# A change to a kernel

A Trainium2 kernel in raw Bass. Each change is traced through the code before it is run; then its result is given, and at the end why.

## The inputs

From the reference program:

~~~python
kernel_name = 'mk_flamingo_gated_d2_seqx_r8_68eb39'
~~~

The reference program's inputs, by name, type and shape:

~~~text
x: float32 [16, 256, 128]
ctx_1024: float32 [16, 1601, 128]
mask_BxS2_bf1: bool [16, 1601]
mask_Bx1xSxS2_ik1: int32 [16, 1, 256, 1601]
g_xattn: float32 [2]
g_ffn: float32 [2]
L0_xattn_Wq: float32 [128, 128]
L0_xattn_bq: float32 [128]
L0_xattn_Wk: float32 [128, 128]
L0_xattn_bk: float32 [128]
L0_xattn_Wv: float32 [128, 128]
L0_xattn_bv: float32 [128]
L0_xattn_Wo: float32 [128, 128]
L0_xattn_bo: float32 [128]
L0_ffn_W_fc: float32 [512, 128]
L0_ffn_ln_w: float32 [512]
L0_ffn_ln_b: float32 [512]
L0_ffn_W_proj: float32 [128, 512]
L1_xattn_Wq: float32 [128, 128]
L1_xattn_Wk: float32 [128, 128]
L1_xattn_Wv: float32 [128, 128]
L1_xattn_Wo: float32 [128, 128]
L1_xattn_bo: float32 [128]
L1_ffn_router_w: float32 [128, 8]
L1_ffn_w1: float32 [8, 128, 256]
L1_ffn_w3: float32 [8, 128, 256]
L1_ffn_w2: float32 [8, 256, 128]
~~~

## The kernel

This version passes the check below. Parts that the changes do not touch are left out, as marked.

~~~python
from contextlib import ExitStack
import concourse.bass as bass
from concourse import mybir
from concourse.alu_op_type import AluOpType as ALU
B, S, D = 16, 256, 128
S2 = 1601
H, DH = 16, 8
P = 128
QT = S // P
KT = -(-S2 // P)
S2P = KT * P
NT = B * QT
FF = 512
NE, FE = 8, 256
HP = H // 2
# ... lines 16 to 18 left out
ROWS_OF_HEADS = 2 * DH
MAX_ROW = NPROD * ROWS_OF_HEADS
BIAS_ROW = MAX_ROW + 6
SCALE = float(DH) ** -0.5
# ... lines 23 to 30 left out
ACT = mybir.ActivationFunctionType
AX = mybir.AxisListType
GROUPS = HP // 2
UNITS = GROUPS * KT * 2
HALF = UNITS // 2
KW = (401, 400, 400, 400)
KO = (0, 401, 801, 1201)
CHUNKS = HP * 2 * QT * 4
# ... lines 39 to 45 stand in the diff
def unit(u):
    g, r = divmod(u, 2 * KT)
    return g, r // 2, 2 * g + r % 2, r % 2
AT_EPI = (6, 9)
AT_MAX_B = 12
AT_EPI_T = 18
AT_EPI_W = 21
# ... lines 53 to 63 stand in the diff
        if x_in is not None:
            dve.wait_ge(x_in, 16)
        for t in range(NT):
            nc.vector.bn_stats(bn[:, t, :], x[:, QT + t, :])
        dve.drain()
        for t in range(NT):
            nc.vector.bn_aggr(mv[:, t, :], bn[:, t, :])
        dve.drain()
        nc.vector.tensor_scalar(ve[:], mv[:, :, 1], LN_EPS, None, ALU.add).then_inc(ve_ready, 1)
        dve.wait_ge(rstd_ready, 1)
    def on_gpsimd(pool):
# ... lines 75 to 77 left out
        nc.gpsimd.tensor_tensor(rstd[:], ve[:], minus_half[:], ALU.pow).then_inc(rstd_ready, 1)
    return on_vector, on_gpsimd
def attention(nc, layer, x, stats, ident, ident_bf, head_of, row_of, d, scratch):
    first = layer == 0
    with ExitStack() as ctx:
        def sb(name, shape, dt):
            return ctx.enter_context(nc.sbuf_tensor(f"a{layer}_{name}", shape, dt))
        def pb(name, shape, dt=F32):
            return ctx.enter_context(nc.psum_tensor(f"a{layer}_{name}", shape, dt))
        def sem(name):
            return ctx.enter_context(nc.semaphore(f"a{layer}_{name}"))
        bn, mv, ve, rstd, minus_half = stats
        kx = sb("kx", [P, 2, HP, S2P], BF16)
        qx = sb("qx", [P, 2, HP, 2, S], BF16)
        vx = sb("vx", [P, 2, KT, H, DH + 1], F32)
# ... lines 93 to 96 left out
        qf = sb("qf", [P, 2, S], F32)
        qr = sb("qr", [P, 2, S], F32)
        qparts = sb("qparts", [P, 3, 2, S], BF16)
        probs = sb("probs", [P, NPB, 2 * S], F32)
        outT = sb("outT", [P, GROUPS, S], F32)
        attn = sb("attn", [P, QT, D], F32)
        attnT = sb("attnT", [P, S], F32)
        rsum = sb("rsum", [P, QT, H], F32)
        step = sb("step", [P, QT, D], F32)
        xn = sb("xn", [P, QT, D], F32)
        xnT = sb("xnT", [P, S], F32)
        mx = sb("mx", [P, QT, HP, 2, 4], F32)
        nm = sb("nm", [P, QT, HP // 2, 2], F32)
        nr = sb("nr", [P, QT, HP // 2, 2], F32)
        nparts = sb("nparts", [P, QT, HP // 2, 2, 3], BF16)
# ... lines 112 to 117 left out
        tgate = sb("tgate", [P, 1], F32)
# ... lines 119 to 123 left out
            keep = sb("keep", [P, S2], BF16)
            all_keep = sb("all_keep", [B, S2], U8)
            ones_kept = sb("ones_kept", [B, S2], BF16)
            bias = sb("bias", [B + 1, S2P], BF16)
        else:
            mask_in = sb("mask_in", [P, QT, S2], I32)
            mbias = sb("mbias", [P, 2, QT, S2], BF16)
            mbiasT = sb("mbiasT", [P, 2, KT, S], BF16)
# ... lines 132 to 138 stand in the diff
        x_in = sem("x_in")
        zeroed = sem("zeroed")
        zeros_kept = sem("zeros_kept")
        bias_ready = sem("bias_ready")
        ready = sem("ready")
        ve_ready, rstd_ready = sem("ve_ready"), sem("rstd_ready")
        scores_ready = sem("scores_ready")
        probs_ready = sem("probs_ready")
# ... lines 147 to 154 left out
        group_copied = sem("group_copied")
# ... lines 156 to 163 left out
        khi_ready = sem("khi_ready")
        kr_ready = sem("kr_ready")
        kmid_ready = sem("kmid_ready")
        ksplit = sem("ksplit")
        qhi_ready = sem("qhi_ready")
        qr_ready = sem("qr_ready")
        qmid_ready = sem("qmid_ready")
        qsplit = sem("qsplit")
# ... lines 172 to 177 stand in the diff
        NPARTS_DMA = 16 * (2 * NPROD + 2)
        with nc.Block() as block:
            stats_dve, stats_pool = layer_norm_stats(nc, block, x, bn, mv, ve, rstd, minus_half,
                                                     ve_ready, rstd_ready, x_in if first else None)
            @block.sync
            def _(sp):
                n = 0
                if first:
                    sp.dma_start(x[:, QT:, :], d["x"].rearrange("b (t p) c -> p (b t) c", p=P)).then_inc(x_in, 16)
# ... lines 187 to 197 left out
                for par in range(2):
                    sp.dma_start(qscr[par, 3].rearrange("p c q -> (p c) q"), qparts[:, 0].rearrange("p j q -> p (j q)"))\
                      .then_inc(zeros_kept, 16)
                if first:
                    sp.wait_ge(bias_ready, 1)
                    sp.dma_start(bscr, bias[:, :]).then_inc(zeros_kept, 16)
                    sp.dma_start(keepscr, ones_kept[:, :]).then_inc(zeros_kept, 16)
                    sp.wait_ge(zeros_kept, 64)
                else:
                    sp.wait_ge(zeros_kept, 32)
# ... lines 208 to 215 stand in the diff
                nc.vector.memset(qparts[:], 0.0).then_inc(zeroed, 1)
                if first:
                    nc.vector.memset(bias[:], 0.0)
                    dve.drain()
                    nc.vector.memset(bias[:, S2:S2P], PADDED)
                    dve.wait_ge(loaded, 16 * 10)
                    nc.vector.tensor_copy(ones_kept[:, :], all_keep[:, :])
                    nc.vector.tensor_scalar(bias[0:B, 0:S2], all_keep[:, :], -1.0, -MASKED,
                                            ALU.add, ALU.mult)
                    dve.drain()
                    nc.vector.tensor_scalar(bq2[:, :], head_of[:, :], bq[:, 0:1], None, ALU.mult)\
# ... lines 227 to 232 left out
            def _(act):
                act.wait_ge(loaded, 16 * (10 if first else 6))
                nc.scalar.activation(tgate[:, :], gate[:, :], ACT.Tanh)
            @block.gpsimd
            def _(pool):
                nc.gpsimd.memset(qx[:], 0.0)
                nc.gpsimd.memset(vx[:], 0.0)
# ... lines 240 to 242 left out
                nc.gpsimd.memset(vx[:, :, 0:KT - 1, :, DH:DH + 1], 1.0)
                pool.drain()
                nc.gpsimd.memset(vx[0:S2 - (KT - 1) * P, :, KT - 1, :, DH:DH + 1], 1.0)
# ... lines 246 to 254 left out
        def pe_body(par, exp, mx_on, prep, vals, epi):
            nxt = 1 - par
# ... lines 257 to 261 left out
            def qk(u):
                g, t, p, _ = unit(u)
                out = scores[u % NSB][:, :]
                mm = nc.tensor.matmul(out, kx[:, par, p, t * P:(t + 1) * P], qx[:, par, p, :, :],
                                      start=True, stop=first)
                if not first:
                    mm = nc.tensor.matmul(out, ident_bf[:, :],
                                          mbiasT[:, par, t:t + 1, :].broadcast_to([P, 2, S]),
                                          start=False, stop=True)
                mm.then_inc(scores_ready, 1)
            def values(u, of=par):
                g, t, p, a = unit(u)
                if t == 0 and a == 0:
                    if g == 0:
                        pe.wait_ge(group_copied, GROUPS - 1)
                    if g >= 2:
# ... lines 278 to 284 stand in the diff
                        mm.then_inc(half_done, 1)
                mm.then_inc(probs_used if u < UNITS - LAG else tail_used, 1)
            def chunk(n):
                p, j, qt, c = n // 16, n // 8 % 2, n // 4 % 2, n % 4
                if n == 0:
                    pe.wait_ge(parts_in[0], NPARTS_DMA)
                    pe.sem_inc(parts_in[0], -NPARTS_DMA)
                if n == CHUNKS // 2:
                    pe.wait_ge(parts_in[1], NPARTS_DMA)
                    pe.sem_inc(parts_in[1], -NPARTS_DMA)
                if n >= NRB:
                    pe.wait_ge(rowmax_read, n - NRB + 1)
                nc.tensor.matmul(rowmax[n % NRB][:, 0:KW[c]], qx[:, nxt, p, j, qt * P:(qt + 1) * P],
                                 kx[:, nxt, p, KO[c]:KO[c] + KW[c]], start=True, stop=True)\
                    .then_inc(rowmax_ready, 1)
                if not exp and n in (1, CHUNKS // 2 + 1):
                    pe.drain().then_inc(half_done, 1)
            def put_maxima(par_of, half, waits):
                pe.wait_ge(nparts_ready, waits)
                shared_free()
                for p in range(HP // 2):
                    for qt in range(QT):
                        o = (p * QT + qt) * P
                        mm = nc.tensor.transpose(shared_bf[0:6, o:o + P],
                                                 nparts[:, qt, p, :, :], ident_bf[:, :])
                mm.then_inc(shared_act, 1)
            nmax = [0]
            for u in range(UNITS):
                if epi and u < LAG:
# ... lines 314 to 316 left out
                if exp and u >= LAG:
                    pe.wait_ge(probs_ready, u - LAG + 1)
                if exp:
                    qk(u)
                if mx_on:
                    for n in chunks_at(u, 0):
                        chunk(n)
                if epi and u < LAG:
                    values(UNITS - LAG + u, nxt)
                if exp and u >= LAG:
                    values(u - LAG)
                if mx_on:
                    for n in chunks_at(u, 1):
                        chunk(n)
                if epi and u == AT_EPI[0]:
                    pe.wait_ge(group_copied, GROUPS)
                    pe.sem_inc(group_copied, -GROUPS)
                if epi and u in AT_EPI:
                    qt = AT_EPI.index(u)
                    shared_free()
                    for g in range(GROUPS):
                        mm = nc.tensor.transpose(shared[:, g * P:(g + 1) * P],
                                                 outT[:, g, qt * P:(qt + 1) * P], ident[:, :])
                    mm.then_inc(shared_dve, 1)
                if exp and u == AT_MAX_B:
                    nmax[0] += 1
                    put_maxima(par, 1, nmax[0])
                if epi and u == AT_EPI_T:
                    pe.wait_ge(attn_ready, 1)
                    shared_free()
                    for qt in range(QT):
                        mm = nc.tensor.transpose(shared[:, qt * P:(qt + 1) * P], attn[:, qt, :], ident[:, :])
                    mm.then_inc(shared_act, 1)
                if epi and u == AT_EPI_W:
                    shared_free()
                    for qt in range(QT):
                        mm = nc.tensor.matmul(shared[:, qt * P:(qt + 1) * P],
                                              attnT[:, qt * P:(qt + 1) * P], wo[:, :], start=True, stop=True)
                    mm.then_inc(shared_dve, 1)
                if prep and u == AT_XN:
                    pe.wait_ge(xn_ready, 1)
                    shared_free()
                    for qt in range(QT):
                        mm = nc.tensor.transpose(shared[:, qt * P:(qt + 1) * P], xn[:, qt, :], ident[:, :])
                    mm.then_inc(shared_act, 1)
                if prep and u == AT_Q:
                    shared_free()
                    nc.tensor.matmul(shared[:, 0:S], wq[:, :], xnT[:, :], start=True, stop=True)\
                        .then_inc(shared_act, 1)
                if prep and u in AT_KP:
                    i = AT_KP.index(u)
                    if i == 0:
                        pe.wait_ge(ctx_in[par], 16)
                        pe.sem_inc(ctx_in[par], -16)
                    shared_free()
                    nc.tensor.matmul(shared[:, 0:KW[i]], wk[:, :], ctxT[:, par, KO[i]:KO[i] + KW[i]],
                                     start=True, stop=True).then_inc(shared_act, 1)
                if mx_on and u == AT_MAX_A:
                    nmax[0] += 1
                    put_maxima(nxt, 0, nmax[0])
                if vals and u in AT_V:
                    shared_free()
                    for t in range(*VT[AT_V.index(u)]):
                        w = min(P, S2 - t * P)
                        o = t % 4 * P
                        mm = nc.tensor.matmul(shared[0:w, o:o + D], ctxT[:, nxt, t * P:t * P + w],
                                              wv[:, :], start=True, stop=True)
                    mm.then_inc(shared_act, 1)
                if vals and not first and u in AT_MASK:
                    shared_free()
                    for t in range(*VT[AT_MASK.index(u)]):
                        w = min(P, S2 - t * P)
                        for qt in range(QT):
                            o = (t % 4 * QT + qt) * P
                            mm = nc.tensor.transpose(shared_bf[0:w, o:o + P],
                                                     mbias[:, nxt, qt, t * P:t * P + w], ident_bf[:, :])
                    mm.then_inc(shared_act, 1)
            if mx_on and not exp:
                pe.drain().then_inc(half_done, 1)
            if exp:
                pe.sem_inc(probs_ready, -(UNITS - LAG))
            if mx_on:
                pe.wait_ge(rowmax_read, CHUNKS)
                pe.sem_inc(rowmax_read, -CHUNKS)
# ... lines 401 to 403 left out
            if nmax[0]:
                pe.sem_inc(nparts_ready, -nmax[0])
            if epi:
                pe.sem_inc(attn_ready, -1)
            if prep:
                pe.sem_inc(xn_ready, -1)
        def act_body(par, exp, mx_on, prep, vals, epi):
            nxt = 1 - par
# ... lines 412 to 415 left out
            def put_maxima(par_of, half, i):
# ... lines 417 to 419 left out
                ins = nc.scalar.activation(
                    qx[MAX_ROW:BIAS_ROW, par_of, 4 * half + 2 * pp:4 * half + 2 * pp + 2, j, :],
                    shared_bf[0:6, 512 * pp:512 * (pp + 1)].rearrange("r (p q) -> r p q", q=S), ACT.Copy,
                    scale=row_of[0:6, j:j + 1])
                if i == 3:
                    ins.then_inc(shared_read, 1)
            def group(g):
                if g < GROUPS - 1:
                    act.wait_ge(probs_used, 2 * KT * (g + 1))
# ... lines 429 to 435 stand in the diff
            for u in range(UNITS):
                if exp:
                    act.wait_ge(scores_ready, u + 1)
                    if u >= NPB:
                        act.wait_ge(probs_used, u - NPB + 1)
                    elif epi and u:
                        act.wait_ge(tail_used, u)
                    nc.scalar.activation(probs[:, u % NPB, :], scores[u % NSB][:, :], ACT.Exp, scale=SCALE)\
                        .then_inc(probs_ready if u < UNITS - LAG else tail_ready, 1)
                if epi and u == NPB - 1:
                    group(GROUPS - 1)
                if exp and u > LAG + 1 and (u - LAG - 1) % (2 * KT) == 2 * KT - 1:
                    group((u - LAG - 1) // (2 * KT))
                if exp and AT_MAX_B <= u < AT_MAX_B + 4:
                    put_maxima(par, 1, u - AT_MAX_B)
                if epi and u == AT_EPI_T:
                    shared_full()
                    nc.scalar.copy(attnT[:, :], shared[:, 0:S]).then_inc(shared_read, 1)
                if prep and u == AT_XN:
                    shared_full()
                    nc.scalar.copy(xnT[:, :], shared[:, 0:S]).then_inc(shared_read, 1)
                if prep and u == AT_Q:
                    shared_full()
                    for j in range(2):
                        ins = nc.scalar.activation(qf[:, j, :], shared[:, 0:S], ACT.Identity,
                                                   scale=head_of[:, j:j + 1], bias=bq2[:, j:j + 1])
                    ins.then_inc(shared_read, 1)
                if prep and u == AT_Q_HI:
# ... lines 464 to 466 left out
                    nc.scalar.copy(qparts[:, 0], qf[:, :, :]).then_inc(qhi_ready, 1)
                if prep and u == AT_Q_MID:
                    act.wait_ge(qr_ready, 1)
                    act.sem_inc(qr_ready, -1)
                    nc.scalar.copy(qparts[:, 1], qr[:, :, :]).then_inc(qmid_ready, 1)
                if prep and u in AT_KP:
                    i = AT_KP.index(u)
# ... lines 474 to 478 left out
                if prep and AT_K_HI <= u < AT_K_HI + 4:
                    i = u - AT_K_HI
# ... lines 481 to 483 left out
                    ins = nc.scalar.copy(kparts[:, 0, KO[i]:KO[i] + KW[i]], kf[:, KO[i]:KO[i] + KW[i]])
                    if i == 3:
                        ins.then_inc(khi_ready, 1)
                if prep and AT_K_MID <= u < AT_K_MID + 4:
                    i = u - AT_K_MID
# ... lines 489 to 491 left out
                    ins = nc.scalar.copy(kparts[:, 1, KO[i]:KO[i] + KW[i]], kr[:, KO[i]:KO[i] + KW[i]])
                    if i == 3:
                        ins.then_inc(kmid_ready, 1)
                if mx_on and AT_MAX_A <= u < AT_MAX_A + 4:
                    put_maxima(nxt, 0, u - AT_MAX_A)
                if vals and u in AT_V:
                    a, b = VT[AT_V.index(u)]
                    w = min(P, S2 - a * P)
                    shared_full()
                    nc.scalar.copy(vx[0:w, nxt, a:b, :, 0:DH],
                                   shared[0:w, 0:(b - a) * D].rearrange("k (t h e) -> k t h e", h=H, e=DH))\
                        .then_inc(shared_read, 1)
                if vals and not first and u in AT_MASK:
                    a, b = VT[AT_MASK.index(u)]
                    w = min(P, S2 - a * P)
                    shared_full()
                    nc.scalar.copy(mbiasT[0:w, nxt, a:b, :],
                                   shared_bf[0:w, 0:(b - a) * S].rearrange("k (t q) -> k t q", q=S))\
                        .then_inc(shared_read, 1)
            if exp:
                act.sem_inc(scores_ready, -UNITS)
            if rounds[0]:
                act.sem_inc(shared_act, -rounds[0])
        def dve_body(par, exp, mx_on, prep, vals, epi, b):
            nxt = 1 - par
            rounds = [0]
# ... lines 518 to 537 stand in the diff
                        p, j, qt, c = n // 16, n // 8 % 2, n // 4 % 2, n % 4
                        dve.wait_ge(rowmax_ready, n + 1)
                        src, dst = rowmax[n % NRB][:, 0:KW[c]], mx[:, qt, p, j, c:c + 1]
                        if first:
                            nc.vector.tensor_reduce(dst, src, AX.X, ALU.max).then_inc(rowmax_read, 1)
                        else:
                            if n == 0:
                                dve.wait_ge(mbias_ready, 1)
                                dve.sem_inc(mbias_ready, -1)
# ... lines 547 to 554 stand in the diff
                    full = shared[:, :].rearrange("q (h e) -> q h e", e=32)
                    nc.vector.reciprocal(rsum[:, qt, :], full[:, :, DH])
                    dve.drain()
                    o = attn[:, qt, :].rearrange("q (h e) -> q h e", e=DH)
                    ins = nc.vector.tensor_tensor(o, full[:, :, 0:DH],
                                                  rsum[:, qt, :].unsqueeze(2).broadcast_to([P, H, DH]), ALU.mult)
                    ins.then_inc(shared_read, 1)
                    dve.drain()
                    if first:
                        ins = nc.vector.tensor_tensor(attn[:, qt, :], attn[:, qt, :], bv[:, :], ALU.add)
                        if qt == 1:
                            ins.then_inc(attn_ready, 1)
# ... lines 567 to 597 stand in the diff
                pool.wait_ge(mbias_free, 1)
                pool.sem_inc(mbias_free, -1)
                for qt in range(QT):
# ... lines 601 to 606 stand in the diff
            pool.wait_ge(qmid_ready, 1)
            pool.sem_inc(qmid_ready, -1)
            nc.gpsimd.tensor_tensor(qparts[:, 2], qr[:, :, :], qparts[:, 1], ALU.subtract).then_inc(qsplit, 1)
            pool.wait_ge(kf_ready, 1)
            pool.sem_inc(kf_ready, -1)
            if first:
                pool.wait_ge(mask_landed, 16)
                pool.sem_inc(mask_landed, -16)
                nc.gpsimd.tensor_tensor(kf[:, :], kf[:, :], keep[:, :], ALU.mult).then_inc(km_ready, 1)
            pool.wait_ge(khi_ready, 1)
            pool.sem_inc(khi_ready, -1)
            if first:
                pool.drain()
            nc.gpsimd.tensor_tensor(kr[:, :], kf[:, :], kparts[:, 0, :], ALU.subtract).then_inc(kr_ready, 1)
            pool.wait_ge(kmid_ready, 1)
            pool.sem_inc(kmid_ready, -1)
            pool.drain()
            nc.gpsimd.tensor_tensor(kparts[:, 2, :], kr[:, :], kparts[:, 1, :], ALU.subtract).then_inc(ksplit, 1)
        def sp_body(par, exp, mx_on, prep, vals, epi, b):
            if prep:
                sp.dma_start(ctxT[:, par, :], d["ctxT"][bass.ds(b + 2, 1)].rearrange("a p k -> p (a k)"))\
                    .then_inc(ctx_in[par], 16)
                if first:
                    sp.dma_start(keep[:, :], keepscr[bass.ds(b + 2, 1), :].broadcast_to([P, S2]))\
                        .then_inc(mask_landed, 16)
                else:
                    sp.dma_start(mask_in[:, :, :], d["mask"][bass.ds(b + 2, 1)]
# ... lines 634 to 636 left out
                sp.dma_start(qscr[par, 0:3].rearrange("s p c q -> (p c) s q"),
# ... lines 638 to 640 left out
                sp.dma_start(kscr[par].rearrange("s p c k -> (p c) s k"), kparts[:, :, :]).then_inc(staged, 16)
# ... lines 642 to 644 left out
            for half in range(2):
                if exp or mx_on:
                    sp.wait_ge(half_done, half + 1)
                if prep:
                    ps = slice(4 * half, 4 * half + 4)
                    for i in range(NPROD):
                        rows = slice(i * ROWS_OF_HEADS, (i + 1) * ROWS_OF_HEADS)
                        sp.dma_start(kx[rows, par, ps, 0:S2], kscr[par, K_PARTS[i], ps].rearrange("p c k -> c p k"))\
                            .then_inc(parts_in[half], 16)
                        sp.dma_start(qx[rows, par, ps].rearrange("c p j q -> c p (j q)"),
                                     qscr[par, Q_PARTS[i], ps].rearrange("p c q -> c p q"))\
                            .then_inc(parts_in[half], 16)
                    sp.dma_start(qx[MAX_ROW:BIAS_ROW, par, ps].rearrange("c p j q -> c p (j q)"),
                                 qscr[par, 3, ps, 0:6].rearrange("p c q -> c p q")).then_inc(parts_in[half], 16)
                    row = bass.ds(b + 2, 1) if first else slice(B, B + 1)
                    sp.dma_start(kx[BIAS_ROW:BIAS_ROW + 1, par, ps, :],
                                 bscr[row, :].unsqueeze(1).broadcast_to([1, 4, S2P]))\
                        .then_inc(parts_in[half], 16)
            if exp:
                sp.sem_inc(half_done, -2)
            elif mx_on:
# ... lines 666 to 668 left out
        before = [(-2, dict(exp=0, mx_on=0, prep=1, vals=0, epi=0)),
                  (-1, dict(exp=0, mx_on=1, prep=1, vals=1, epi=0))]
        steady = dict(exp=1, mx_on=1, prep=1, vals=1, epi=1)
        after = [(B - 2, dict(exp=1, mx_on=1, prep=0, vals=1, epi=1)),
                 (B - 1, dict(exp=1, mx_on=0, prep=0, vals=0, epi=1)),
                 (B, dict(exp=0, mx_on=0, prep=0, vals=0, epi=1))]
        def whole(eng, body, with_batch):
            def one(b, par, flags):
                if with_batch:
                    body(par, b=b, **flags)
                else:
                    body(par, **flags)
            for b, flags in before:
                one(b, b % 2, flags)
            with eng.Fori(0, (B - 2) // 2) as i:
                for par in range(2):
                    one(i * 2 + par, par, steady)
            for b, flags in after:
                one(b, b % 2, flags)
        with nc.Block() as block:
            @block.tensor
            def _(eng):
                nonlocal pe
                pe = eng
                pe.sem_inc(probs_used, UNITS - LAG)
                whole(eng, pe_body, False)
            @block.scalar
            def _(eng):
                nonlocal act
                act = eng
                act.sem_inc(tail_ready, LAG)
                act.sem_inc(group_copied, GROUPS - 1)
                whole(eng, act_body, False)
            @block.vector
            def _(eng):
                nonlocal dve
                dve = eng
                whole(eng, dve_body, True)
            @block.gpsimd
            def _(eng):
# ... lines 709 to 715 stand in the diff
                sp = eng
                sp.sem_inc(parts_free, 1)
                whole(eng, sp_body, True)
                sp.drain()
def ternary_ffn(nc, x, stats, ident, d):
    FC = FF // P
    LANES = 4
    with ExitStack() as ctx:
        def sb(name, shape, dt=F32):
            return ctx.enter_context(nc.sbuf_tensor(f"f0_{name}", shape, dt))
        def sem(name):
            return ctx.enter_context(nc.semaphore(f"f0_{name}"))
        bn, mv, ve, rstd, minus_half = stats
# ... lines 729 to 739 left out
        tgate = sb("tgate", [P, 1])
        xn = sb("xn", [P, LANES, D])
# ... lines 742 to 749 left out
        pa = [ctx.enter_context(nc.psum_tensor(f"f0_pa{i}", [P, 512], F32)) for i in range(LANES)]
        pb = [ctx.enter_context(nc.psum_tensor(f"f0_pb{i}", [P, 512], F32)) for i in range(LANES)]
# ... lines 752 to 754 left out
        xn_ready = sem("xn_ready")
# ... lines 756 to 766 left out
        with nc.Block() as block:
            stats_dve, stats_pool = layer_norm_stats(nc, block, x, bn, mv, ve, rstd, minus_half,
# ... lines 769 to 777 left out
            def _(pe):
# ... lines 779 to 782 left out
                with pe.Fori(0, NT // LANES):
                    for i in range(LANES):
                        pe.wait_ge(xn_ready, i + 1)
                        nc.tensor.transpose(pa[i][:, 0:P], xn[:, i, :], ident[:, :]).then_inc(xnT_ready, 1)
                    for i in range(LANES):
                        pe.wait_ge(xnT_copied, i + 1)
                        nc.tensor.matmul(pb[i][:, :], xnT[:, i, :], w[0][:, :], start=True, stop=True)\
                            .then_inc(fc_ready, 1)
                    for i in range(LANES):
                        pe.wait_ge(hn_ready, i + 1)
                        for c in range(FC):
                            mm = nc.tensor.transpose(pa[i][:, c * P:(c + 1) * P],
                                                     hn[:, i, c * P:(c + 1) * P], ident[:, :])
                        mm.then_inc(hT_ready, 1)
                    for i in range(LANES):
                        pe.wait_ge(hT_copied, i + 1)
                        for c in range(FC):
                            mm = nc.tensor.matmul(pb[i][:, 0:D], hT[:, i, c, :], w[1][:, c, :],
                                                  start=(c == 0), stop=(c == FC - 1))
                        mm.then_inc(proj_ready, 1)
                    pe.wait_ge(proj_read, LANES)
                    for s in (xn_ready, xnT_copied, hn_ready, hT_copied, proj_read):
                        pe.sem_inc(s, -LANES)
            @block.scalar
            def _(act):
                act.wait_ge(loaded, 80)
                nc.scalar.activation(tgate[:, :], gate[:, :], ACT.Tanh)
                with act.Fori(0, NT // LANES):
                    for i in range(LANES):
                        act.wait_ge(xnT_ready, i + 1)
                        nc.scalar.copy(xnT[:, i, :], pa[i][:, 0:P]).then_inc(xnT_copied, 1)
                    for i in range(LANES):
                        act.wait_ge(fc_ready, i + 1)
                        nc.scalar.activation(h[:, i, :], pb[i][:, :], ACT.Gelu).then_inc(gelu_ready, 1)
                    for i in range(LANES):
                        act.wait_ge(hT_ready, i + 1)
                        for c in range(FC):
                            ins = nc.scalar.activation(hT[:, i, c, :], pa[i][:, c * P:(c + 1) * P], ACT.Identity,
                                                       scale=lw[:, c:c + 1], bias=lb[:, c:c + 1])
                        ins.then_inc(hT_copied, 1)
# ... lines 823 to 833 left out
            def normalise(dve, i):
                dve.wait_ge(hrs_ready, i + 1)
                nc.vector.tensor_scalar(hn[:, i, :], h[:, i, :], hmv[:, i, 0:1], hrs[:, i:i + 1],
                                        ALU.subtract, ALU.mult).then_inc(hn_ready, 1)
            @block.vector
            def _(dve):
                nc.vector.memset(ones[:], 1.0)
                dve.wait_ge(loaded, 80)
                for i in range(2):
                    nc.vector.tensor_reduce(part[:, i:i + 1], flat[i], AX.X, ALU.add, apply_absolute_value=True)
                dve.drain().then_inc(mag_ready, 1)
                dve.wait_ge(sums_ready, 1)
                nc.vector.tensor_scalar(gam[:, :], pa[0][:, 0:2], 1.0 / (D * FF), GAMMA_EPS, ALU.mult, ALU.add)
# ... lines 847 to 849 left out
                for i in range(2):
                    nc.vector.tensor_scalar(mag[:, i, :], flat[i], rgam[:, i:i + 1], 0.5, ALU.mult, ALU.is_gt)
                    nc.vector.tensor_scalar(neg[:, i, :], flat[i], rgam[:, i:i + 1], -0.5, ALU.mult, ALU.is_lt)
                dve.drain()
                for i in range(2):
                    nc.vector.tensor_tensor(flat[i], mag[:, i, :], neg[:, i, :], ALU.subtract)
                dve.drain().then_inc(w_ready, 1)
                stats_dve(dve)
                with dve.Fori(0, NT // LANES) as n:
                    for i in range(LANES):
                        t = n * LANES + i
                        nc.vector.tensor_scalar(xn[:, i, :], x[:, bass.ds(t + QT, 1), :].rearrange("p a c -> p (a c)"),
                                                mv[:, bass.ds(t, 1), 0], rstd[:, bass.ds(t, 1)],
                                                ALU.subtract, ALU.mult).then_inc(xn_ready, 1)
                    for i in range(LANES):
# ... lines 865 to 869 left out
                        nc.vector.tensor_scalar(hve[:, i:i + 1], hmv[:, i, 1:2], LN_EPS, None, ALU.add)\
# ... lines 871 to 874 left out
                    for i in range(LANES):
                        dve.wait_ge(proj_ready, i + 1)
                        at = x[:, bass.ds(n * LANES + i + QT, 1), :].rearrange("p a c -> p (a c)")
                        nc.vector.scalar_tensor_tensor(out=at, in0=pb[i][:, 0:D], scalar=tgate[:, 0:1], in1=at,
                                                       op0=ALU.mult, op1=ALU.add).then_inc(proj_read, 1)
                    for s in (gelu_ready, hrs_ready, proj_ready):
                        dve.sem_inc(s, -LANES)
def expert_ffn(nc, x, stats, ident, d, out):
    TT = 4
# ... lines 884 to 886 left out
    with ExitStack() as ctx:
        def sb(name, shape, dt=F32):
            return ctx.enter_context(nc.sbuf_tensor(f"f1_{name}", shape, dt))
        def pb(name):
            return ctx.enter_context(nc.psum_tensor(f"f1_{name}", [P, 512], F32))
        def sem(name):
            return ctx.enter_context(nc.semaphore(f"f1_{name}"))
        bn, mv, ve, rstd, minus_half = stats
# ... lines 895 to 900 left out
        tgate = sb("tgate", [P, 1])
        xn = sb("xn", [P, TT, D])
# ... lines 903 to 909 left out
        both = sb("both", [P, TT])
# ... lines 911 to 917 left out
        pt = pb("pt")
        pg = [pb("pg0"), pb("pg1")]
        pu = [pb("pu0"), pb("pu1")]
        po = [pb("po0"), pb("po1")]
        loaded = sem("loaded")
        ve_ready, rstd_ready = sem("ve_ready"), sem("rstd_ready")
        xn_ready = sem("xn_ready")
# ... lines 925 to 940 left out
        with nc.Block() as block:
            stats_dve, stats_pool = layer_norm_stats(nc, block, x, bn, mv, ve, rstd, minus_half,
                                                     ve_ready, rstd_ready)
            @block.sync
            def _(sp):
# ... lines 946 to 952 left out
                with sp.Fori(0, NG // 2) as n:
                    for k in range(2):
                        sp.wait_ge(res_ready, k + 1)
                        sp.dma_start(out_v[:, bass.ds((n * 2 + k) * TT, TT), :], res[:, k]).then_inc(stored[k], 16)
# ... lines 957 to 962 left out
            def _(pe):
                pe.wait_ge(loaded, 96)
                with pe.Fori(0, NG):
                    pe.wait_ge(xn_ready, 1)
                    for i in range(TT):
                        mm = nc.tensor.transpose(pt[:, i * P:(i + 1) * P], xn[:, i, :], ident[:, :])
                    mm.then_inc(xnT_ready, 1)
                    pe.wait_ge(xnT_copied, 1)
                    for i in range(TT):
                        mm = nc.tensor.matmul(pt[:, i * NE:(i + 1) * NE], xnT[:, i * P:(i + 1) * P], router[:, :],
                                              start=True, stop=True)
                    mm.then_inc(logits_ready, 1)
                    for e in range(NE + 1):
# ... lines 976 to 983 left out
                        if e > 0:
# ... lines 985 to 988 left out
                            for i in range(TT):
                                for c in range(FC):
                                    mm = nc.tensor.matmul(po[f % 2][:, i * P:(i + 1) * P],
                                                          hT[:, (f * FC + c) % 4, i * P:(i + 1) * P],
                                                          w2[:, f, c, :], start=(c == 0), stop=(c == FC - 1))
                            mm.then_inc(expert_ready, 1)
                    pe.wait_ge(expert_read, NE)
                    pe.sem_inc(xn_ready, -1)
# ... lines 997 to 1000 left out
            def _(act):
                act.wait_ge(loaded, 96)
                nc.scalar.activation(tgate[:, :], gate[:, :], ACT.Tanh)
                with act.Fori(0, NG):
                    act.wait_ge(xnT_ready, 1)
                    nc.scalar.copy(xnT[:, :], pt[:, :]).then_inc(xnT_copied, 1)
# ... lines 1007 to 1022 left out
            def tiles(dve, n, half):
                for i in range(TT):
                    t = n * TT + i
                    ins = nc.vector.tensor_scalar(xn[:, i, :], x[:, bass.ds(t + QT, 1), :].rearrange("p a c -> p (a c)"),
                                                  mv[:, bass.ds(t, 1), 0], rstd[:, bass.ds(t, 1)],
                                                  ALU.subtract, ALU.mult)
                ins.then_inc(xn_ready, 1)
# ... lines 1030 to 1037 left out
                nc.vector.tensor_tensor(eq[:], eq[:], below[:, :, :].unsqueeze(1).broadcast_to([P, TT, NE, NE]), ALU.mult)
                dve.drain()
                nc.vector.tensor_tensor(gt[:], gt[:], eq[:], ALU.add)
                dve.drain()
                nc.vector.tensor_reduce(rank[:], gt[:], AX.X, ALU.add)
# ... lines 1043 to 1045 left out
                nc.vector.tensor_tensor(picked[:], sel[:], logits[:], ALU.mult)
                dve.drain()
                nc.vector.tensor_reduce(both[:], picked[:], AX.X, ALU.add)
                dve.drain()
                nc.vector.scalar_tensor_tensor(out=lead[:], in0=logits[:], scalar=2.0,
                                               in1=both[:, :].unsqueeze(2).broadcast_to([P, TT, NE]),
                                               op0=ALU.mult, op1=ALU.subtract).then_inc(lead_ready, 1)
                for e in range(NE + 1):
                    for c in range(FC if e < NE else 0):
# ... lines 1055 to 1057 left out
                        if k == 2:
                            dve.wait_ge(th_ready, 1)
                            nc.vector.tensor_scalar(th[:], th[:], 0.5, 0.5, ALU.mult, ALU.add)
                            dve.drain()
                            nc.vector.tensor_tensor(comb[:], th[:], sel[:], ALU.mult)
# ... lines 1063 to 1065 left out
                        nc.vector.tensor_tensor(hT[:, k % 4, :], pu[k % 2][:, :], sg[:, k % 2, :], ALU.mult)\
                            .then_inc(hidden_ready, 1)
                        dve.drain().then_inc(sg_used, 1)
                    if e > 0:
                        f = e - 1
                        dve.wait_ge(expert_ready, f + 1)
                        for i in range(TT):
                            src, dst, wt = po[f % 2][:, i * P:(i + 1) * P], acc[:, i, :], comb[:, i, f:f + 1]
                            if f == 0:
                                ins = nc.vector.tensor_scalar(dst, src, wt, None, ALU.mult)
                            else:
                                ins = nc.vector.scalar_tensor_tensor(out=dst, in0=src, scalar=wt, in1=dst,
                                                                     op0=ALU.mult, op1=ALU.add)
                        ins.then_inc(expert_read, 1)
                        dve.drain()
                dve.wait_ge(res_free, half + 1)
                nc.vector.scalar_tensor_tensor(out=res[:, half], in0=acc[:], scalar=tgate[:, 0:1],
                                               in1=x[:, bass.ds(n * TT + QT, TT), :], op0=ALU.mult, op1=ALU.add)\
# ... lines 1084 to 1090 left out
            def _(dve):
# ... lines 1092 to 1094 left out
                with dve.Fori(0, NG // 2) as n:
                    for half in range(2):
                        tiles(dve, n * 2 + half, half)
                    dve.sem_inc(res_free, -2)
def flamingo(nc, d, out):
    with ExitStack() as ctx:
        def sb(name, shape, dt=F32):
            return ctx.enter_context(nc.sbuf_tensor(name, shape, dt))
        x = sb("x", [P, NT + QT, D])
        stats = (sb("bn", [P, NT, 6]), sb("mv", [P, NT, 2]), sb("ve", [P, NT]), sb("rstd", [P, NT]),
# ... lines 1105 to 1109 left out
        kscr = nc.dram_tensor("key_parts", [2, 3, HP, 2 * DH, S2], BF16, kind="Internal").ap()
        qscr = nc.dram_tensor("query_parts", [2, 4, HP, 2 * DH, 2 * S], BF16, kind="Internal").ap()
# ... lines 1112 to 1114 left out
        with nc.Block() as block:
# ... lines 1116 to 1122 left out
            def _(dve):
                nc.vector.memset(x[:, 0:QT, :], 0.0)
# ... lines 1125 to 1175 left out
~~~

## The check

Each version is built for the chip and then run in the instruction-level simulator with its race detector on. The run must end, and the outputs must be finite and agree with the reference within bounds. A version can fail by a data race, a semaphore race, a deadlock, NaN or inf, wrong values, a read of memory that it has not written, or a refusal by the build. The simulator fills memory that was never written with NaN and refuses most reads of bytes that still belong to an earlier tile.

## Change 1, to the kernel above

~~~diff
--- before.py
+++ after.py
@@ -39,7 +39,7 @@
 LAG = 3
 NSB = 3
 NPB = 4
-NRB = 2
+NRB = 3
 def chunks_at(u, after=None):
     return [n for n in range(CHUNKS) if n * 203 // CHUNKS // 2 == u
             and after in (None, n * 203 // CHUNKS % 2)]
@@ -53,11 +53,14 @@
 AT_XN = 25
 AT_Q = 28
 AT_KP = (31, 34, 37, 40)
-AT_MAX_A = 54
-AT_V = (60, 63, 66, 69)
-AT_MASK = (72, 76, 80, 84)
+AT_MAX_A = 57
+AT_V = (60, 64, 68, 71)
+AT_MASK = (74, 78, 82, 86)
+SPLIT = 5
+HALF_MAX = 50
+assert all(n >= CHUNKS // 2 for u in range(HALF_MAX + 1, UNITS) for n in chunks_at(u))
 AT_Q_HI, AT_Q_MID = 30, 36
-AT_K_HI, AT_K_MID = 44, 56
+AT_K_HI, AT_K_MID = 44, 63
 VT = ((0, 4), (4, 8), (8, 12), (12, 13))
 def layer_norm_stats(nc, block, x, bn, mv, ve, rstd, minus_half, ve_ready, rstd_ready, x_in=None):
     def on_vector(dve):
@@ -132,7 +135,7 @@
             masked = sb("masked", [P, 2, KW[0]], BF16)
         rowmax = [pb(f"rowmax{i}", [P, 512]) for i in range(NRB)]
         scores = [pb(f"scores{i}", [P, 512]) for i in range(NSB)]
-        pv = [pb(f"pv{i}", [P, 512]) for i in range(2)]
+        sums = pb("sums", [P, 2, S])
         shared = pb("shared", [P, 512])
         shared_bf = shared[:, :].bitcast(BF16)
         loaded = sem("loaded")
@@ -172,6 +175,8 @@
         staged = sem("staged")
         parts_free = sem("parts_free")
         xn_ready = sem("xn_ready")
+        step_ready = sem("step_ready")
+        step_added = sem("step_added")
         attn_ready = sem("attn_ready")
         nparts_ready = sem("nparts_ready")
         kscr, qscr, bscr, keepscr = scratch
@@ -208,8 +213,7 @@
             @block.vector
             def _(dve):
                 nc.vector.memset(kx[:], 0.0)
-                nc.vector.memset(pv[0][:], 0.0)
-                nc.vector.memset(pv[1][:], 0.0)
+                nc.vector.memset(sums[:], 0.0)
                 nc.vector.memset(probs[:], 1.0)
                 nc.vector.memset(outT[:], 1.0)
                 dve.drain()
@@ -278,7 +282,7 @@
                         pe.wait_ge(group_copied, g - 1)
                 for j in range(2):
                     row = 32 * (2 * a + j)
-                    mm = nc.tensor.matmul(pv[g % 2][row:row + DH + 1, 0:S], vx[:, of, t, 2 * p + j, :],
+                    mm = nc.tensor.matmul(sums[row:row + DH + 1, g % 2, :], vx[:, of, t, 2 * p + j, :],
                                           probs[:, u % NPB, j * S:(j + 1) * S],
                                           start=(t == 0), stop=(t == KT - 1), skip_group_check=True)
                     if j == 0 and u in (HALF - LAG + 1, UNITS - LAG - 1):
@@ -429,7 +433,7 @@
                 else:
                     act.wait_ge(tail_used, LAG)
                     act.sem_inc(tail_used, -LAG)
-                nc.scalar.copy(outT[:, g, :], pv[g % 2][:, 0:S]).then_inc(group_copied, 1)
+                nc.scalar.copy(outT[:, g, :], sums[:, g % 2, :]).then_inc(group_copied, 1)
             if epi:
                 act.wait_ge(probs_used, UNITS - LAG)
                 act.sem_inc(probs_used, -(UNITS - LAG))
@@ -518,20 +522,19 @@
             def shared_full():
                 rounds[0] += 1
                 dve.wait_ge(shared_dve, rounds[0])
-            def split_maxima(half):
-                dve.drain()
-                nc.vector.tensor_reduce(nm[:], mx[:, :, 4 * half:4 * half + 4, :, :], AX.X, ALU.max, negate=True)
-                dve.drain()
-                nc.vector.tensor_copy(nparts[:, :, :, :, 0], nm[:])
-                dve.drain()
-                nc.vector.tensor_tensor(nr[:], nm[:], nparts[:, :, :, :, 0], ALU.subtract)
-                dve.drain()
-                nc.vector.tensor_copy(nparts[:, :, :, :, 1], nr[:])
-                dve.drain()
-                nc.vector.tensor_tensor(nparts[:, :, :, :, 2], nr[:], nparts[:, :, :, :, 1], ALU.subtract)\
-                    .then_inc(nparts_ready, 1)
-            if exp:
-                split_maxima(1)
+            def split_maxima(half, i):
+                dve.drain()
+                if i == 0:
+                    nc.vector.tensor_reduce(nm[:], mx[:, :, 4 * half:4 * half + 4, :, :], AX.X, ALU.max, negate=True)
+                elif i == 1:
+                    nc.vector.tensor_copy(nparts[:, :, :, :, 0], nm[:])
+                elif i == 2:
+                    nc.vector.tensor_tensor(nr[:], nm[:], nparts[:, :, :, :, 0], ALU.subtract)
+                elif i == 3:
+                    nc.vector.tensor_copy(nparts[:, :, :, :, 1], nr[:])
+                else:
+                    nc.vector.tensor_tensor(nparts[:, :, :, :, 2], nr[:], nparts[:, :, :, :, 1], ALU.subtract)\
+                        .then_inc(nparts_ready, 1)
             for u in range(UNITS):
                 if mx_on:
                     for n in chunks_at(u):
@@ -547,8 +550,10 @@
                             nc.vector.tensor_tensor_reduce(masked[:, n % 2, 0:KW[c]], src,
                                                            mbias[:, nxt, qt, KO[c]:KO[c] + KW[c]], 1.0, PADDED, ALU.add, ALU.max, dst)\
                                 .then_inc(rowmax_read, 1)
-                    if CHUNKS // 2 - 1 in chunks_at(u):
-                        split_maxima(0)
+                if mx_on and HALF_MAX <= u < HALF_MAX + SPLIT:
+                    split_maxima(0, u - HALF_MAX)
+                if exp and u < SPLIT:
+                    split_maxima(1, u)
                 if epi and u in AT_EPI:
                     qt = AT_EPI.index(u)
                     shared_full()
@@ -567,31 +572,38 @@
                     elif qt == 1:
                         dve.drain().then_inc(attn_ready, 1)
                 if epi and u == AT_EPI_W:
+                    dve.wait_ge(step_added, 1)
+                    dve.sem_inc(step_added, -1)
                     shared_full()
                     nc.vector.tensor_tensor(step[:], shared[:, 0:S].rearrange("q (t c) -> q t c", t=QT),
                                             bo[:, :].unsqueeze(1).broadcast_to([P, QT, D]), ALU.add)\
                         .then_inc(shared_read, 1)
-                    dve.drain()
-                    at = x[:, bass.ds(b * QT, QT), :]
-                    nc.vector.scalar_tensor_tensor(out=at, in0=step[:], scalar=tgate[:, 0:1], in1=at,
-                                                   op0=ALU.mult, op1=ALU.add)
-                if prep and u == AT_EPI_W + 1:
-                    for qt in range(QT):
-                        ins = nc.vector.tensor_scalar(xn[:, qt, :],
-                                                      x[:, bass.ds((b + 3) * QT + qt, 1), :].rearrange("p a c -> p (a c)"),
-                                                      mv[:, bass.ds((b + 2) * QT + qt, 1), 0],
-                                                      rstd[:, bass.ds((b + 2) * QT + qt, 1)],
-                                                      ALU.subtract, ALU.mult)
-                    ins.then_inc(xn_ready, 1)
+                    dve.drain().then_inc(step_ready, 1)
             if rounds[0]:
                 dve.sem_inc(shared_dve, -rounds[0])
             if mx_on:
                 dve.sem_inc(rowmax_ready, -CHUNKS)
                 if not first:
                     dve.drain().then_inc(mbias_free, 1)
-        def pool_body(par, exp, mx_on, prep, vals, epi):
+        def pool_body(par, exp, mx_on, prep, vals, epi, b):
+            def residual():
+                pool.wait_ge(step_ready, 1)
+                pool.sem_inc(step_ready, -1)
+                at = x[:, bass.ds(b * QT, QT), :]
+                nc.gpsimd.tensor_scalar(step[:], step[:], tgate[:, 0:1], None, ALU.mult)
+                pool.drain()
+                nc.gpsimd.tensor_tensor(at, at, step[:], ALU.add).then_inc(step_added, 1)
             if not prep:
+                if epi:
+                    residual()
                 return
+            for qt in range(QT):
+                ins = nc.gpsimd.tensor_scalar(xn[:, qt, :],
+                                              x[:, bass.ds((b + 3) * QT + qt, 1), :].rearrange("p a c -> p (a c)"),
+                                              mv[:, bass.ds((b + 2) * QT + qt, 1), 0],
+                                              rstd[:, bass.ds((b + 2) * QT + qt, 1)],
+                                              ALU.subtract, ALU.mult)
+            ins.then_inc(xn_ready, 1)
             if not first:
                 pool.wait_ge(mask_landed, 16)
                 pool.sem_inc(mask_landed, -16)
@@ -601,6 +613,8 @@
                     ins = nc.gpsimd.tensor_scalar(mbias[:, par, qt, :], mask_in[:, qt, :], 0.0, MASKED,
                                                   ALU.is_equal, ALU.mult)
                 ins.then_inc(mbias_ready, 1)
+            if epi:
+                residual()
             pool.wait_ge(qhi_ready, 1)
             pool.sem_inc(qhi_ready, -1)
             nc.gpsimd.tensor_tensor(qr[:, :, :], qf[:, :, :], qparts[:, 0], ALU.subtract).then_inc(qr_ready, 1)
@@ -709,7 +723,8 @@
                 nonlocal pool
                 pool = eng
                 pool.sem_inc(mbias_free, 2)
-                whole(eng, pool_body, False)
+                pool.sem_inc(step_added, 1)
+                whole(eng, pool_body, True)
             @block.sync
             def _(eng):
                 nonlocal sp
~~~

### Trace

**Step 1. The hunks.**
- `NRB = 3`: a third `rowmax` bank, and a new wait distance in `chunk`.
- `AT_MAX_A`, `AT_V`, `AT_MASK` and `AT_K_MID` move later; `SPLIT`, `HALF_MAX` and an assert are new.
- `pv[0]`, `pv[1]` become one PSUM tensor `sums` of shape `[P, 2, S]`.
- Semaphores `step_ready` and `step_added` are new.
- The setup memset covers `sums`.
- `values` writes `sums[row:row + DH + 1, g % 2, :]`.
- `group` copies `sums[:, g % 2, :]` on ScalarE.
- `split_maxima` becomes five steps, one per unit, at u = 0..4 and u = 50..54.
- The residual add and the `xn` normalisation move from VectorE to GpSimd; `pool_body` gains `b`.
- `step_added` is primed with 1.

**Step 2. PSUM space.** Before: 2 `rowmax` + 3 `scores` + 2 `pv` + 1 `shared` = 8 banks. After: 3 + 3 + `sums` + 1. `sums` holds 2 × 256 × 4 = 2048 bytes per partition, exactly one bank. The total is 8 × 2048 = 16384 bytes, which fits. Since `sums` is exactly one bank, `sums[:, 0, :]` (bytes 0 to 1023) and `sums[:, 1, :]` (bytes 1024 to 2047) share one bank.

**Step 3. Constants.** KT = 13, GROUPS = 4, UNITS = 104, HALF = 52, CHUNKS = 128. The assert covers u ≥ 51, which needs n·203//128 ≥ 102. For n = 63: 12789//128 = 99, so u = 49. For n = 64: 12992//128 = 101, so u = 50. For n = 65: 13195//128 = 103, so u = 51. Every chunk at u ≥ 51 has n ≥ 65, and the assert holds.

**Step 4. Do the accumulation groups in `sums` clear each other's bits?** The Trainium skill, "PSUM — Partial Sum Buffer", states that a start matmul clears the written-bits, not the data, over the whole bank in the quadrants it writes. Group g covers units 26g to 26g+25, with `start=(t == 0)`. `values` is called in unit order, and the same page states that matmuls start and complete in program order. Group 1's starts (units 26, 27) therefore follow group 0's last matmul (unit 25). The tail `values(101..103, nxt)` is issued at u = 0..2, before `values(0)` at u = 3. Rows 0, 32, 64, 96 lie in four quadrants. No group is reopened after its bits are cleared, so the sums stay right.

**Step 5. Does ScalarE read the bank while TensorE writes it?** The copy:
`act.wait_ge(probs_used, 2 * KT * (g + 1))`, then `nc.scalar.copy(outT[:, g, :], sums[:, g % 2, :]).then_inc(group_copied, 1)`.
`group(0)` is issued where (u − 4) % 26 == 25, that is u = 29, after `Exp(29)`. It waits for `probs_used` ≥ 26, the end of `values(25)`, and reads all 128 partitions of the first half of the bank.

TensorE after `values(25)` at u = 28:
- u = 29: `probs_ready` ≥ 27, then `values(26)`, with g = 1, t = 0, a = 0. The waits are under `if g == 0` and `if g >= 2`, so g = 1 has none. It writes `sums[0:9, 1, :]` and `sums[32:41, 1, :]`.
- u = 30: `probs_ready` ≥ 28, `values(27)`, rows 64 and 96.
- u = 31, 32: `values(28)` and `values(29)` need `Exp(28)` and `Exp(29)`, both issued before the copy.

None of these waits involves `group_copied`. In the other direction, the copy waits only on `values(25)`; `Exp(29)` waits on `probs_used` ≥ 26 and `scores_ready` ≥ 30, and `qk(29)` precedes `values(26)`. Nothing orders the copy against `values(26)` to `values(29)`. They touch the same bank in the same quadrants. The PSUM page warns that two engines on one bank and quadrant collide even at disjoint columns. With `pv[0]` and `pv[1]` these accesses went to separate banks. This is a PSUM bank conflict between a TensorE write and a ScalarE read.

**Step 6. The other groups and the first occurrence.** `values(52)` (g = 2) waits for `group_copied` ≥ 1, the copy of group 0 only, while `group(1)` at u = 55 reads the second half: the same overlap. `values(78)` waits for ≥ 2 and overlaps `group(2)` at u = 81. `values(0)` waits for ≥ 3, while `group(3)` is issued at ScalarE's u = 3 after `tail_used` ≥ 3, and TensorE issues `values(0)` at its u = 3 once `probs_ready` ≥ 1. The first body with `exp=1, epi=1` is b = 0, so the earliest conflict is `group(3)` reading half 1 against `values(0)` writing half 0, at u = 3 of the first steady trip.

**Step 7. `rowmax` with three banks.** Chunk n writes `rowmax[n % 3]` after `pe.wait_ge(rowmax_read, n - NRB + 1)`: n = 3 waits for 1, the read of chunk 0; n = 127 waits for 125, the read of chunk 124, the same bank. Across bodies `pe.wait_ge(rowmax_read, CHUNKS)` covers chunks 0 to 2.

**Step 8. Spread `split_maxima`.** Each step opens with `dve.drain()`. At u = 50, chunk 64 writes `mx` at p = 4 while step 0 reads p = 0..3, finished at u = 49. At u = 0, chunks 0 and 1 write p = 0 while step 0 reads p = 4..7. `nparts_ready` rises at u = 4 and u = 54, and TensorE consumes it at u = 12 and u = 57. The rewrite of `nparts` at u = 51 comes after VectorE's wait on `rowmax_ready` for chunks that TensorE issues after the transposes of u = 12. The rewrite at u = 1 follows later chunks in the same way.

**Step 9. `step` handshake.** `step_added` starts at 1. VectorE waits, takes it to 0, writes `step`, and `dve.drain().then_inc(step_ready, 1)`. GpSimd waits, scales `step`, drains, adds into `x`, and raises `step_added`. Each `epi` body has one of each, including b = 14, 15, 16 through the `not prep` branch. `step`, `x` and `tgate` are in SBUF, which GpSimd may use. The residual waits on VectorE's u = 21, which depends on TensorE's u = 21, not on later GpSimd work, so no cycle forms.

**Step 10. `xn` on GpSimd.** It reads `x` at tile (b+3)·2 and the residual writes tile b·2: disjoint within a body. The next body's `xn` write follows `pool.wait_ge(qhi_ready, 1)`, which traces back through `AT_Q` to the copy of `xnT` and so to the transposes reading `xn`. The same chain delays the next `xn_ready` increment only past u = 30, or past `kmid_ready` at ScalarE's u = 66, while TensorE's `pe.sem_inc(xn_ready, -1)` stands at the end of its body. The increment and the decrement are unordered, though the next wait passes only after both. This is a possible semaphore complaint, first at b = −1, where without `exp` TensorE's tail also waits on other engines. The bodies of `shared_free` and `shared_full` are left out.

**Step 11. Forecast.** The bank conflict in `sums` is unordered on every schedule, from b = 0, u = 3, and recurs four times per body. The `xn_ready` ordering of step 10 could be met earlier but is only possible, since the sum reached by the wait is the same in both orders. The version is expected to fail by a PSUM bank conflict between `group`'s copy and `values`.

Verdict before the run: it fails with a data race (chance of passing: 14 in 100).

### Result

The version failed with a data race.

~~~text
PsumBankConflict: PSUM bank conflict (core 0): Activation READ(a0_sums) and the earlier PE WRITE(a0_sums) both use PSUM bank 6, partitions 0-31, and nothing orders them: the earlier instruction is PE instruction #187 and engine Activation is only synchronized with PE instructions through #177.
Prior Instruction I-592 :  PE Matmult out=[dt.float32@a0_sums_set:[[512, 9], [1, 256]]] in=[dt.float32@a0_probs_set+1024:[[2048, 128], [1, 256]], dt.float32@a0_vx_set+144:[[3744, 128], [1, 9]]] start_tensor_calc=False stop_tensor_calc=False tile_size=(128, 32) tile_position=(0, 0) 
Current Instruction I-3397 : ACT TensorCopy out=[dt.float32@a0_outT_set+768:[[1024, 128], [1, 256]]] in=[dt.float32@a0_sums_set+256:[[512, 128], [1, 256]]]  update:S[a0_group_copied]++1
  Fil
~~~

## Why change 1 failed

Another version passed the same check. Against the failing version (the hunks that bear on the fault; 3 others are left out):

~~~diff
--- before.py
+++ after.py
@@ -39,7 +39,7 @@
 LAG = 3
 NSB = 3
 NPB = 4
-NRB = 3
+NRB = 2
 def chunks_at(u, after=None):
     return [n for n in range(CHUNKS) if n * 203 // CHUNKS // 2 == u
             and after in (None, n * 203 // CHUNKS % 2)]
@@ -135,7 +136,7 @@
             masked = sb("masked", [P, 2, KW[0]], BF16)
         rowmax = [pb(f"rowmax{i}", [P, 512]) for i in range(NRB)]
         scores = [pb(f"scores{i}", [P, 512]) for i in range(NSB)]
-        sums = pb("sums", [P, 2, S])
+        pv = [pb(f"pv{i}", [P, 512]) for i in range(2)]
         shared = pb("shared", [P, 512])
         shared_bf = shared[:, :].bitcast(BF16)
         loaded = sem("loaded")
@@ -213,7 +214,8 @@
             @block.vector
             def _(dve):
                 nc.vector.memset(kx[:], 0.0)
-                nc.vector.memset(sums[:], 0.0)
+                nc.vector.memset(pv[0][:], 0.0)
+                nc.vector.memset(pv[1][:], 0.0)
                 nc.vector.memset(probs[:], 1.0)
                 nc.vector.memset(outT[:], 1.0)
                 dve.drain()
@@ -282,7 +284,7 @@
                         pe.wait_ge(group_copied, g - 1)
                 for j in range(2):
                     row = 32 * (2 * a + j)
-                    mm = nc.tensor.matmul(sums[row:row + DH + 1, g % 2, :], vx[:, of, t, 2 * p + j, :],
+                    mm = nc.tensor.matmul(pv[g % 2][row:row + DH + 1, 0:S], vx[:, of, t, 2 * p + j, :],
                                           probs[:, u % NPB, j * S:(j + 1) * S],
                                           start=(t == 0), stop=(t == KT - 1), skip_group_check=True)
                     if j == 0 and u in (HALF - LAG + 1, UNITS - LAG - 1):
@@ -433,7 +435,7 @@
                 else:
                     act.wait_ge(tail_used, LAG)
                     act.sem_inc(tail_used, -LAG)
-                nc.scalar.copy(outT[:, g, :], sums[:, g % 2, :]).then_inc(group_copied, 1)
+                nc.scalar.copy(outT[:, g, :], pv[g % 2][:, 0:S]).then_inc(group_copied, 1)
             if epi:
                 act.wait_ge(probs_used, UNITS - LAG)
                 act.sem_inc(probs_used, -(UNITS - LAG))
~~~

`sums = pb("sums", [P, 2, S])` holds 2 × 256 × 4 = 2048 bytes per partition, so both halves share bank 6.

I-3397 writes `a0_outT_set+768` (768 / 256 = 3) and reads `a0_sums_set+256`: it is `group(3)` copying `sums[:, 1, :]`. I-592 writes `sums[0:9, 0, :]` with `start_tensor_calc=False`, from `probs` offset 1024 (slot 2) and `vx` offset 144 (t = 1): `values(2)`, j = 0, issued at TensorE's u = 5 after `probs_ready` ≥ 3.

The copy is issued after `Exp(3)`, whose `scores_ready` ≥ 4 orders ScalarE only behind `qk(3)`; `tail_used` covers only the tail. Group 0 waits on `pe.wait_ge(group_copied, GROUPS - 1)`, three copies, not the fourth. So `values(0)` to `values(3)` are unordered against the copy.

The rule is in the Trainium skill, "PSUM — Partial Sum Buffer", and the message agrees: two engines on one bank and quadrant at once collide, even at disjoint columns. A chip would be harmed when they overlap: a collision error and wrong data in the read (not run).

The same waits stand in the passing kernel, where `pv[0]` and `pv[1]` are separate banks. The repair restores `pv[g % 2]` in `values` and `group`, and `NRB = 2` frees the eighth bank. This cures the fault.

The trace in hindsight. The forecast was right by the right cause. Steps 2 and 5 decided it, and step 6 named the copy, `group(3)` at b = 0. Step 6 paired the copy with `values(0)`; the message names `values(2)`, a later write in the same unordered window.

Step 10 rested partly on the left-out `shared_free` and `shared_full`. Its `xn_ready` doubt raised no complaint in bodies b = −2 and b = −1, which precede the conflict. The failing run stops at the conflict in b = 0, so it does not test that ordering in later bodies. Three hunks of the passing version are not printed, so the diff shown does not tell whether it keeps the lines of steps 8 to 10.

To carry over. When two PSUM buffers that alternate between a matmul writer and a ScalarE or VectorE reader are merged into one tensor, compute the bytes per partition. If both halves share a 2 KiB bank and quadrant, check that the copy of one half is ordered against the matmuls into the other half.
